# A change to a kernel

A Trainium2 kernel in Tile. Each change is traced through the code before it is run; then its result is given, and at the end why.

## The inputs

From the reference program:

~~~python
kernel_name = 'mk_gnn_resnorm_d1_gnn_r8_36cd62'
_drawn_inputs = setup_inputs
def setup_inputs(seed: int=0):
    np.random.seed(seed)
    _w = jnp.asarray
    def _rec_inputs():
        import jax
        import jax.numpy as jnp
        _gk = jax.random.key(seed)
        x = -0.000202 + 1 * jax.random.normal(jax.random.fold_in(_gk, 1), (12500, 128), jnp.float32)
        _s = jax.random.randint(jax.random.fold_in(_gk, 2), (100000,), 0, 12500, jnp.int32)
        _d = jax.random.randint(jax.random.fold_in(_gk, 3), (100000,), 0, 12500, jnp.int32)
        _loop = jnp.arange(12500, dtype=jnp.int32)
        src = jnp.concatenate([_s, _d, _loop])
        dst = jnp.concatenate([_d, _s, _loop])
        _o = jnp.argsort(dst, stable=True)
        src = src[_o]
        dst = dst[_o]
        edge_attr_128 = -4.21973e-05 + 0.999841 * jax.random.normal(jax.random.fold_in(_gk, 11), (212500, 128), jnp.float32)
        return (x, src, dst, edge_attr_128)
    x, src, dst, edge_attr_128 = _rec_inputs()
    def _L0_gnn_setup():
        import jax, jax.numpy as jnp
        import numpy as np
        NUM_HEADS = 8
        BN_EPS = 1e-05
        ATTN_EPS = 1e-06
        key = jax.random.key(seed)
        N, E, D = (6250, 75000, 128)
        ks = jax.random.split(key, 7)
        s = 1.0 / np.sqrt(D).astype(np.float32)
        return {'x': jax.random.normal(ks[0], (N, D), jnp.float32), 'edge_attr': jax.random.normal(ks[1], (E, D), jnp.float32), 'WQ': jax.random.normal(ks[2], (D, D), jnp.float32) * s, 'WK': jax.random.normal(ks[3], (D, D), jnp.float32) * s, 'WV': jax.random.normal(ks[4], (D, D), jnp.float32) * s, 'WE': jax.random.normal(ks[5], (D, D), jnp.float32) * s, 'bn_gamma': jnp.ones((D,), jnp.float32), 'bn_beta': jnp.zeros((D,), jnp.float32), 'edge_index': jax.random.randint(ks[6], (2, E), 0, N, dtype=jnp.int32)}
    _L0_gnn_all = _L0_gnn_setup()
    _L0_gnn_in = {k: v for k, v in _L0_gnn_all.items() if k in ('WQ', 'WK', 'WV', 'WE', 'bn_gamma', 'bn_beta')}
    del _L0_gnn_all
    return {'x': x, 'src': src, 'dst': dst, 'edge_attr_128': edge_attr_128, 'L0_gnn_WQ': _L0_gnn_in['WQ'], 'L0_gnn_WK': _L0_gnn_in['WK'], 'L0_gnn_WV': _L0_gnn_in['WV'], 'L0_gnn_WE': _L0_gnn_in['WE'], 'L0_gnn_bn_gamma': _L0_gnn_in['bn_gamma'], 'L0_gnn_bn_beta': _L0_gnn_in['bn_beta']}
def setup_inputs(seed=0):
    import zlib
    import numpy as np
    out = dict(_drawn_inputs(seed))
    spreads = {'L0_gnn_bn_gamma': (1.0, 0.2), 'L0_gnn_bn_beta': (0.0, 0.1)}
    factors = {}
    for name, (base, spread) in spreads.items():
        noise = np.random.default_rng([zlib.crc32(name.encode()), seed]).standard_normal(out[name].shape)
        drawn = base * np.exp(spread * noise) if base else spread * noise
        out[name] = jnp.asarray(drawn.astype(out[name].dtype))
    for name, factor in factors.items():
        out[name] = (out[name] * factor).astype(out[name].dtype)
    return out
~~~

## The kernel

This version passes the check below. Parts that the changes do not touch are left out, as marked.

~~~python
from contextlib import ExitStack
import concourse.bass as bass
import concourse.tile as tile
from concourse import mybir
from concourse.bass import ds
from concourse._compat import with_exitstack
F32 = mybir.dt.float32
BF16 = mybir.dt.bfloat16
U8 = mybir.dt.uint8
I32 = mybir.dt.int32
AF = mybir.ActivationFunctionType
OP = mybir.AluOpType
AX = mybir.AxisListType
ET = mybir.EngineType
P = 128
H = 8
DH = 16
W = P + H
G = 12
U = 6
B = 4
WN = 64
CH = 512
# ... lines 24 to 30 stand in the diff
SEC = RUN * U
RING = 1024
MARGIN = 64
PAD = 2 * MARGIN + WN
COLS = 108
LOAD = 12
V_LOAD = 12
# ... lines 38 to 44 stand in the diff
SP_ROWS = 24
FIRST_ROW = 6
ROW_LAG = 2
NSEM = 6
V_COLS = 54
V_PITCH = 80
# ... lines 51 to 57 stand in the diff
    sizes = [U] * n + [r] * (r > 0) + list(LAST)
    assert n > 1 and len(sizes) % 2 == 0
    starts = [sum(sizes[:g]) for g in range(len(sizes))]
    cuts = list(range(0, N - 64, CH)) + [N - 64, N]
    due = {}
    at = [t * N // T for t in starts]
    low = [max(0, a - MARGIN) for a in at]
    high = [min(N, a + MARGIN) for a in at]
    for j, c in enumerate(cuts[1:]):
        need = (c + (64 if c < N - CH else 24)) * T
        g = next((g for g, t in enumerate(starts) if t * N >= need), None)
        if g is not None:
            due.setdefault(g, []).append(j)
            low[g] = max(low[g], c)
    shift = [a // RING * RING - PAD + RING * wraps(a, b) for a, b in zip(low, high)]
    return sizes, starts, cuts, due, [float(a) for a in low + high + shift]
def wraps(low, high):
    return high + WN > (low // RING + 1) * RING
def col_plan(sizes):
    full = sizes.count(U) // 2
    groups, end = [], P
    while FIRST_COL + -(-end // COLS) - 1 + COL_LAG < full:
        groups.append(max(NX, FIRST_COL + -(-end // COLS) - 1 + COL_LAG))
        end += P
    assert sorted(set(groups)) == groups
    return groups
def row_plan(sizes):
    full, used = sizes.count(U) // 2, set()
    groups, end = [], P
    while True:
# ... lines 88 to 92 left out
        used.add(g)
        groups.append(g)
        end += P
def v_plan(sizes):
    full, used = sizes.count(U) // 2, set(row_plan(sizes))
    tiles, at, end = [], [], P
    while True:
        m = FIRST_COL + -(-end // V_COLS)
# ... lines 101 to 105 left out
        used.add(g)
# ... lines 107 to 131 left out
):
# ... lines 133 to 135 left out
    NW = dstb.shape[1]
    usizes, ustarts, cuts, due, bounds = plan(N, T)
    NG = NW // 2
    sizes = [usizes[2 * g] + usizes[2 * g + 1] for g in range(NG)]
    starts = [ustarts[2 * g] for g in range(NG)]
    NCH = len(cuts) - 1
    assert D == P and NW == len(usizes)
    PSUM = {"ps_e": 4, "ps_q": 2}
    ctx.enter_context(tc.manual_schedule())
    consts = ctx.enter_context(tc.tile_pool(name="consts", bufs=1))
# ... lines 146 to 150 left out
    wp = lps.enter_context(tc.tile_pool(name="work", bufs=2))
    tps = ExitStack()
    tab = tps.enter_context(tc.tile_pool(name="table", bufs=1))
    late = []
# ... lines 155 to 157 left out
    assert usizes[:2 * full] == [U] * (2 * full)
# ... lines 159 to 162 left out
    iota_ps, spare_ps = small_ps[:, 2 * P:3 * P], sum_ps[:, W + P:W + 2 * P]
    def exp_ps(g):
        c = 4 * P - (g % 2 + 1) * G * H
        return small_ps[:, c:c + G * H].rearrange("p (t h) -> p t h", h=H)
    nxg = min(NX, sum(k == G for k in sizes))
    SRC, REL = {}, {}
    def section(names, s, of):
        n = min(SEC, T - s * SEC)
        t = wp.tile([P, SEC], I32, name=names, bufs=2)
        if s:
            nc.sync.dma_start(t[:, :n], of[:, s * SEC:s * SEC + n])
        return t
    def load_section(s):
        SRC[s] = section("srcs", s, src)
        REL[s] = section("rel", s, dst)
    def part(secs, e, n):
        a = e % SEC
        assert a + n <= SEC
        return secs[e // SEC][:, a:a + n]
    load_section(0)
    nc.scalar.dma_start(SRC[0][:, :nxg * G], src[:, :nxg * G])
    w_kv = consts.tile([P, 2 * P], F32, name="w_kv")
    nc.sync.dma_start(w_kv[:, :P], wk)
    nc.sync.dma_start(w_kv[:, P:], wv)
    col_ids = consts.tile([P, 2 * PITCH], I32, name="col_ids")
    v_ids = consts.tile([P, 2 * V_PITCH], I32, name="v_ids")
    row_ids = consts.tile([P, 2 * R_PITCH], I32, name="row_ids")
    hx = consts.tile([P, N + P], F32, name="hx")
    hx8 = hx.bitcast(U8)
    loaded = [0]
    def load_xT(upto):
        while loaded[0] < min(upto, N):
            c = loaded[0]
            n = min(512 if c < 1024 else 1024, N - c)
# ... lines 197 to 204 stand in the diff
    def load_rest():
        nc.scalar.dma_start(base_i, bass.AP(tensor=dstb.tensor, offset=dstb.offset, ap=[[0, P], [1, NW]]))
        nc.scalar.dma_start(REL[0], dst[:, :SEC])
        nc.scalar.dma_start(w_q, wq)
        nc.scalar.dma_start(w_e, we)
        nc.scalar.dma_start(SRC[0][:, nxg * G:], src[:, nxg * G:SEC])
    def load_last():
        for j in (0, 1):
            fill_ring(j)
        load_col_ids()
        load_section(1)
        nc.sync.dma_start(gb[:, 0:1], gamma)
        nc.sync.dma_start(gb[:, 1:2], beta)
    def xt_tile():
        if late:
            return late[0].tile([P, 4, P], F32, name="xtl", bufs=1)
        return tab.tile([P, 4, P], F32, name="xt", bufs=2)
    io_i = xt_tile().bitcast(I32)[:, 0, :]
    nc.gpsimd.iota(io_i, pattern=[[1, P]], base=0, channel_multiplier=0)
    pi_i = consts.tile([P, 1], I32, name="pi_i")
    nc.gpsimd.iota(pi_i, pattern=[[0, 1]], base=0, channel_multiplier=1)
    nc.vector.tensor_copy(iota_ps, io_i)
    piota = consts.tile([P, 1], F32, name="piota")
    nc.vector.tensor_copy(piota, pi_i)
    ident = consts.tile([P, P], F32, name="ident")
    nc.vector.tensor_scalar(ident, iota_ps, piota, None, op0=OP.is_equal)
    wiota = consts.tile([P, 1], F32, name="wiota")
    nc.vector.tensor_copy(wiota[:WN], piota[:WN])
    nc.vector.tensor_scalar(wiota[WN:], piota[WN:], float(-WN), None, op0=OP.add)
    cent = consts.tile([P, P], F32, name="cent")
    nc.vector.tensor_scalar(cent, ident, -1.0 / P, None, op0=OP.add)
    ones = consts.tile([P, 1], F32, name="ones")
    nc.vector.memset(ones, 1.0)
    eps = consts.tile([P, 1], F32, name="eps")
    nc.vector.memset(eps, 1e-5)
    nc.vector.memset(hx[:, N:], 0.0)
    stats = consts.tile([P, NCH, 6], F32, name="stats")
    KV, XG, SLOT, PAIR = {}, {}, {}, {}
    free = list(range(NSLOT))
    pending = list(range(nxg, NG))
# ... lines 245 to 255 left out
    def gather(out, table, e, g=None):
        d = nc.gpsimd.indirect_dma_start(out=out, out_offset=None, in_=table,
                                         in_offset=bass.IndirectOffsetOnAxis(ap=part(SRC, e, 1), axis=0))
# ... lines 259 to 262 left out
    BY = {}
    def by(key, step):
        BY[key] = step
        return step
# ... lines 267 to 270 left out
    def pace(step):
        if queued:
            f, *a = queued.pop(0)
            tc.add_manual_dep(f(*a).ins, step.ins.name,
# ... lines 275 to 278 left out
    assert -(-tot // (2 * COLS)) <= P and LOAD <= ROOM and V_LOAD <= ROOM
    row_tiles = row_plan(usizes)
    tot_rows = len(row_tiles) * P
    assert row_tiles == sorted(row_tiles)
# ... lines 283 to 286 left out
    XV = {}
# ... lines 288 to 290 left out
    BY_ROW = {}
    XC = {}
    nc.vector.memset(col_ids, 0)
    def load_ids(to, n, first, total, batch=ROOM):
        two = to.rearrange("p (k n) -> p k n", k=2)
        m, rest = divmod(total, 2 * n)
        for p, j, k, c, w in ((0, 0, m, 2, n), (m, 0, 1, 1, min(rest, n)), (m, 1, 1, 1, rest - n)):
            for b, a in enumerate(range(0, w, batch)):
# ... lines 299 to 305 left out
        load_ids(row_ids, SP_ROWS, tot, tot_rows, LOAD)
        load_ids(v_ids, V_COLS, tot + tot_rows, tot_v, V_LOAD)
    def addresses():
        nc.vector.tensor_scalar(row_ids, row_ids, 8 * P, None, op0=OP.mult)
        for ids in (col_ids, v_ids):
            nc.vector.tensor_scalar(ids, ids, 4, HX, op0=OP.mult, op1=OP.add)
    def whole_words(at, start, last):
        return at.with_bounds(min_val=start, max_val=start + 4 * last, guaranteed_mod_val=0, out_of_modulus=4)
    def load_at(engine, ids, q, pitch, k, n, of):
        at, n = q % 2 * pitch + k * ROOM, min(of, n - k * of)
        _, offs = nc.values_load_multi_w_load_instructions(
            ids[q // 2:q // 2 + 1, at:at + n], engines=(engine,), min_val=HX,
            max_val=HX + 4 * (N - 1), skip_runtime_bounds_check_because="node ids")
        return [o.with_bounds(min_val=HX, max_val=HX + 4 * (N - 1), guaranteed_mod_val=0, out_of_modulus=4)
                for o in offs]
    def column(at):
        return hx8[:, ds(at - HX, 4)].bitcast(F32)
    OFFV = {}
    def load_v(g, k):
        q = g - FIRST_COL
        if 0 <= q < -(-tot_v // V_COLS):
            OFFV[g, k] = load_at(ET.DVE, v_ids, q, V_PITCH, k, V_COLS, V_LOAD)
    def fetch_v(g, k, a=0, n=V_LOAD):
        offs = OFFV.get((g, k), ())[a:a + n]
# ... lines 330 to 336 stand in the diff
        q = g - FIRST_COL
        if 0 <= q < -(-tot // COLS):
            OFFS[g, k] = load_at(ET.Activation, col_ids, q, PITCH, k, COLS, LOAD)
    def fetch_cols(g, k):
# ... lines 341 to 347 stand in the diff
        return col_tiles[q // P - 1] if 0 < q // P <= len(col_tiles) and q % P < COLS else None
    def fetch_rows(g):
        q = g - FIRST_ROW
        if not 0 <= q < -(-tot_rows // SP_ROWS):
            return
        for b, c in enumerate(range(0, SP_ROWS, LOAD)):
            at, n = q % 2 * R_PITCH + b * ROOM, min(LOAD, SP_ROWS - c)
            _, offs = nc.values_load_multi_w_load_instructions(
                row_ids[q // 2:q // 2 + 1, at:at + n], engines=(ET.SP,), min_val=0,
                max_val=(N - 1) * 8 * P, skip_runtime_bounds_check_because="node ids")
            fetch_some(range(q * SP_ROWS + c, tot_rows), offs)
    def fetch_some(rs, offs):
        for r, off in zip(rs, offs):
            k = r // P
            if r % P == 0:
                BY_ROW[k] = late[0].tile([P, 2 * P], F32, name="byrow", bufs=2)
            d = nc.sync.dma_start(BY_ROW[k][r % P:r % P + 1, :].bitcast(U8), kvb[ds(off, 8 * P)].unsqueeze(0))
            d.then_inc(rows_in[k % NSEM], 16)
            tc.no_tile_sem_insts.add(d.ins.name)
            tc.add_to_no_dep_group(f"rows{k}", d.ins)
    def rows_out(g):
        k = (g - FIRST_ROW - ROW_LAG + 1) * SP_ROWS // P - 1
        if 0 <= k < len(row_tiles) and g == FIRST_ROW + -(-P * (k + 1) // SP_ROWS) - 1 + ROW_LAG:
            w = nc.scalar.wait_ge(rows_in[k % NSEM], 16 * P * (k // NSEM + 1))
            tc.declare_fence(w.ins, group=f"rows{k}")
            step = nc.scalar.activation(KV[row_tiles[k]](U - 1, U, 0, 2 * P)[:, 0, :], BY_ROW[k], AF.Copy)
            tc.declare_no_dep(step.ins, group=f"rows{k}", reason="the semaphore of the rows")
    PAIRS = {}
    def cols_mm(g, v=False):
        t = XV[v_at.index(g)] if v and g in v_at else XC[col_tile(g)] if not v and col_tile(g) is not None else None
# ... lines 378 to 417 left out
    def turn_x(g, a, act=None):
        XT[g, a] = xt_tile()
# ... lines 420 to 422 left out
        evac(XT[g, a], ps, act)
    def project(g, a, ps_kv, act=None):
        for c in (0, 2):
            ps = ps_kv()
            for j in (0, 1):
                nc.tensor.matmul(ps[:, j, :], XT[g, a][:, c + j, :], w_kv, start=True, stop=True)
            evac(KV[g](a + c, a + c + 2, 0, 2 * P), ps, act)
        if a == G - B and (g % 2 or g == nxg - 1):
            free.append(PAIR[g // 2])
            load_kv()
    def within(f, g):
        return f(g) if 0 <= g < NG else None
    runs = []
    for w, k in enumerate(usizes):
        if runs and runs[-1][2] == k and runs[-1][1] - runs[-1][0] < RUN:
            runs[-1][1] = w + 1
        else:
            runs.append([w, w + 1, k])
    def rel(e, n):
        return part(REL, e, n).bitcast(F32)
    def vw(r, as_int=False):
        a = part(REL, ustarts[r[0]], (r[1] - r[0]) * r[2])
        return (a if as_int else a.bitcast(F32)).rearrange("p (g k) -> p g k", k=r[2])
# ... lines 446 to 458 stand in the diff
    def fill_ring(j):
        c, n = j * CH, min(CH, N - j * CH)
        nc.sync.dma_start(in_ring(c, n), xT[:, c:c + n])
    def keep_h(j):
        if j < NY - 2:
            nc.sync.dma_start(hT[:, j * CH:(j + 1) * CH], in_ring(j * CH, CH))
# ... lines 465 to 484 stand in the diff
        nc.vector.tensor_sub(lim[:, :NW - 1], base_f[:, 1:], base_f[:, :NW - 1])
        nc.vector.memset(lim[:, NW - 1:], float(P))
        of = lim.rearrange("p (g h) -> p g h", h=2)
        for h in (0, 1):
            r = slice(h * WN, (h + 1) * WN)
            nc.vector.tensor_scalar(keep[r], of[r, :, h], wiota[r], None, op0=OP.is_gt)
        nc.vector.memset(carry[:WN], 0.0)
        nc.vector.tensor_scalar(carry[WN:], of[WN:, :, 1], wiota[WN:], None, op0=OP.is_equal)
        nc.vector.tensor_scalar(lim, lim, WN - 0.5, None, op0=OP.min)
    def place(r, later=None):
        nc.vector.tensor_copy(vw(r), vw(r, True))
        nc.vector.tensor_tensor(vw(r), vw(r), bc(base_f, r), op=OP.subtract)
        n = (r[1] - r[0]) // 2
        if n:
            t = wp.tile([P, RUN // 2], F32, name="ends", bufs=2)
            a = [v.rearrange("p (g h) k -> p g h k", h=2)[:, :, 0, r[2] - 1]
                 for v in (vw(r)[:, :2 * n, :], bc(lim, [r[0], r[0] + 2 * n, r[2]]))]
            ENDS.extend(t[:, i:i + 1] for i in range(n))
            nc.vector.tensor_tensor(t[:, :n], *a, op=OP.is_equal)
        end = ustarts[r[0]] + (r[1] - r[0]) * r[2]
        for t in range(ustarts[r[0]], end, P // G * G):
            n = min(P // G * G, end - t)
            steps = [(turn_places, t, n), (store_places, t, n)]
# ... lines 508 to 512 left out
    def turn_places(t, n):
        of = rel(t, n)
        if t + n <= full * G:
            assert t % G == n % G == 0
            turned_of = xt_tile()[:, 0, :]
# ... lines 518 to 521 left out
    def store_places(t, n):
        row = wp.tile([P, P], U8, name="relrow", bufs=2)
# ... lines 524 to 527 left out
        else:
            assert t >= full * G
# ... lines 530 to 539 left out
    def load_quad(q):
        t = late[0].tile([P, RQ, U * P], U8, name="rbq", bufs=2)
# ... lines 542 to 546 left out
    def load_rel(g):
        if g // RQ in quads:
            return
        RB[g] = wp.tile([P, U * P], U8, name="rb", bufs=2)
# ... lines 551 to 554 left out
    mv = consts.tile([P, 2], F32, name="mv")
    ab = consts.tile([P, 2], F32, name="ab")
    flat = stats.rearrange("p c k -> p (c k)")
    NPRE = NCH - 3
    pre = consts.tile([P, 3], F32, name="pre")
    nc.vector.memset(pre[:, 0:1], 1.0)
    npre = consts.tile([P, 3], F32, name="npre")
# ... lines 562 to 566 left out
    def norm_scale(at=0):
        nc.vector.bn_aggr(mv, flat[:, at:])
        nc.scalar.activation(ab[:, 0:1], mv[:, 1:2], AF.Sqrt, bias=eps)
        nc.vector.reciprocal(ab[:, 0:1], ab[:, 0:1])
# ... lines 571 to 574 left out
    warm = consts.tile([P, 1], F32, name="warm")
    bad_i = consts.tile([1, 1], I32, name="bad_i")
    def check(i):
        if i < len(runs):
            tmp = xt_tile().rearrange("p a b -> p (a b)")[:, :RUN * U] \
                .rearrange("p (g k) -> p g k", k=U)
            r = runs[i]
            v = tmp[:, :r[1] - r[0], :r[2]]
            nc.vector.tensor_tensor(v, vw(r), bc(lim, r), op=OP.is_gt)
            n, k = (r[1] - r[0]) // 2 * 2 or 1, max(1, r[2] - 1)
            if r[0] % 2 == 0 and r[2] > 1:
                first = [a[:, :n].rearrange("p (a b) k -> p a b k", b=min(n, 2))[:, :, 0, :k]
                         for a in (v, vw(r), bc(lim, r))]
                nc.vector.tensor_tensor(*first, op=OP.is_ge)
            else:
                assert r[1] - r[0] == 1
            nc.vector.scalar_tensor_tensor(v, vw(r), 0.0, v, op0=OP.is_lt, op1=OP.add,
                                           accum_out=bad[:, i:i + 1])
        elif i == len(runs):
            t = wp.tile([P, 1], F32, name="bad1", bufs=1)
            nc.vector.tensor_reduce(t, bad, axis=AX.X, op=OP.add)
# ... lines 596 to 602 left out
    assert B4 == CH
# ... lines 604 to 619 left out
    EA, OH, OT, XW, BASE, MSG, OS, AT, AGG = ({} for _ in range(9))
    def nt(g):
        return sizes[g]
    def halves(g):
        return [(0, usizes[2 * g]), (usizes[2 * g], nt(g))]
    def banks(g):
        if nt(g) == G:
            return FULL_BANKS
        return [(name, range(a, b), kind * (b - a)) for name, kind in (("ps_e", "e"), ("ps_q", "q"))
                for a, b in halves(g)]
    def load(i):
        EA[i] = wp.tile([P, G, P], F32, name="ea", bufs=2)
        nc.sync.dma_start(EA[i].rearrange("p a b -> p (a b)")[:, :nt(i) * P],
                          eaT[:, starts[i] * P:(starts[i] + nt(i)) * P])
    def project_main(g):
        part = [table_tile(3 * (g % 2) + a) for a in range(G // B)]
        KV[g] = lambda a, b, c, n=P: part[a // B][:, a % B:a % B + b - a, c:c + n]
        for a in range(0, G, B):
            project(g, a, lambda: turned().rearrange("p (a b) d -> p a (b d)", b=2), True)
    def load_base(g):
        if g not in BASE and g < NG:
            n = 2 if g % 2 == 0 and g + 1 < NG else 1
            _, at = nc.values_load_multi_w_load_instructions(
                base_at[0:1, 2 * g:2 * (g + n)], engines=(ET.Activation,), min_val=HX, max_val=HX + 4 * N,
                skip_runtime_bounds_check_because="node ids")
            at = [whole_words(a, HX, N) for a in at]
            for k in range(n):
# ... lines 647 to 653 stand in the diff
        n, m = usizes[2 * g], usizes[2 * g + 1]
        k = n + m
        t = wp.tile([P, G * WN + 1], F32, name="oh", bufs=3)
        one = t[:, :k * WN].rearrange("p (a b) -> p a b", b=WN)
        OH[g] = [one[:, j, :] for j in range(k)] + [ENDS[g] if g < len(ENDS) else t[:, G * WN:]]
        r = rel(starts[g], k)
        if g >= len(ENDS):
            assert g == NG - 1
            nc.vector.tensor_tensor(OH[g][k], r[:, n - 1:n], lim[:, 2 * g:2 * g + 1], op=OP.is_equal)
        by(("one", g), nc.vector.tensor_tensor(one, iota_ps[:, None, :WN].to_broadcast([P, k, WN]),
                                               r[:, :, None].to_broadcast([P, k, WN]), op=OP.is_equal))
    def turned_onehot(g):
        OT[g] = wp.tile([P, U * P], F32, name="ot", bufs=2)
        if usizes[2 * g] == usizes[2 * g + 1] == U:
            by(("ot", g), nc.vector.tensor_scalar(OT[g], RB[g], wiota, None, op0=OP.is_equal))
        else:
            for h in (0, 1):
                r, m = slice(h * WN, (h + 1) * WN), usizes[2 * g + h] * P
                nc.vector.tensor_scalar(OT[g][r, :m], RB[g][r, :m], wiota[r], None, op0=OP.is_equal)
    PQ, QS = {}, {}
    def q_mm(g):
        PQ[g] = sum_ps[:, W:W + P]
        return nc.tensor.matmul(PQ[g], XW[g], w_q, start=True, stop=True)
    def q_out(g):
        QS[g] = wp.tile([P, P], F32, name="qs", bufs=2)
        nc.scalar.activation(QS[g], PQ[g], AF.Copy, scale=0.25)
    BANK, FACTOR = {}, {}
    def eh_mm(g):
        BANK[g] = []
        for name, tiles, kinds in banks(g):
            BANK[g].append(psp.tile([P, B, P], F32, name=name, bufs=PSUM[name]))
            for k, (j, kind) in enumerate(zip(tiles, kinds)):
# ... lines 686 to 695 left out
    SENT, PARTS = {}, {}
    SS, RZ = {}, {}
# ... lines 698 to 701 left out
    def in_runs(g, tiles):
        runs = [[tiles[0], tiles[0] + 1]]
        for j in tiles[1:]:
            if j == runs[-1][1] and (g in SLOT or j % B):
                runs[-1][1] += 1
            else:
                runs.append([j, j + 1])
        return runs
    def products(g, which=None):
        for i, (_, tiles, _) in enumerate(banks(g)):
            if which is not None and i not in which:
                continue
            by_k, runs = BANK[g][i][:, :len(tiles), :], in_runs(g, tiles)
            if g in SLOT and len(runs) == 2:
                (a, b), (c, d) = runs
                n = b - a
                assert c - a == G // 2 and d - c == n
                kv = KV[g](0, G, 0).rearrange("p (h t) d -> p h t d", h=2)[:, :, a:b, :]
                step = nc.vector.tensor_tensor(kv, kv, by_k.rearrange("p (h t) d -> p h t d", h=2), op=OP.mult)
            else:
                k = 0
                for a, b in runs:
                    kv = KV[g](a, b, 0)
                    step = nc.vector.tensor_tensor(kv, kv, by_k[:, k:k + b - a, :], op=OP.mult)
                    k += b - a
            PARTS.setdefault(g, []).append(step)
    def scores(g, h=None):
        if not h:
            SS[g] = wp.tile([P, G, H], F32, name="s", bufs=1)
        for a, b in ranges(g, h):
            step = nc.vector.tensor_reduce(SS[g][:, a:b, :], KV[g](a, b, 0).rearrange("p t (h d) -> p t h d", d=DH),
                                           axis=AX.X, op=OP.add)
        PARTS.setdefault(g, []).append(step)
    def clip_exp(g, h=None):
        a, b = (0, nt(g)) if h is None else halves(g)[h]
        if not h:
            MSG[g] = wp.tile([P, G, W], F32, name="msg", bufs=2)
# ... lines 739 to 741 left out
        nc.scalar.activation(MSG[g][:, a:b, P:], s, AF.Exp)
    def message(g, h=None):
        for a, b in ranges(g, h):
            step = nc.vector.tensor_tensor(
                MSG[g][:, a:b, :P].rearrange("p t (h d) -> p t h d", d=DH),
                KV[g](a, b, P).rearrange("p t (h d) -> p t h d", d=DH),
                exp_ps(g)[:, a:b, :, None].to_broadcast([P, b - a, H, DH]), op=OP.mult)
        SENT[g] = step
        if g in SLOT and h != 0:
            if g >= nxg:
                tc.declare_fence(step.ins, group=f"kv{g}")
            free.append(SLOT[g])
            load_kv()
    def gather_sum(g):
        AGG[g] = sum_ps[:, :W]
        n, m = usizes[2 * g:2 * g + 2]
        assert min(n, m) > 1
        for j in range(max(n, m)):
            if j == min(n, m) - 1:
                if g:
                    nc.tensor.matmul(AGG[g][0:1, :], carry[:, g - 1:g], OS[g - 1], start=False, stop=False)
                nc.tensor.matmul(AGG[g][WN:WN + 1, :], OH[g][n + m], MSG[g][:, n - 1, :], start=False, stop=False)
            for h, k in ((0, n), (1, m)):
                if j < k:
# ... lines 766 to 778 stand in the diff
            AT[g].rearrange("p (h d) -> p h d", d=DH), OS[g][:, :P].rearrange("p (h d) -> p h d", d=DH),
            keep[:, g:g + 1], RZ[g][:, :, None].to_broadcast([P, H, DH]), op0=OP.mult, op1=OP.mult))
    NEW = {}
    def add_x(g):
        NEW[g] = ps = (psp.tile([P, 4, P], F32, name="ps_q", bufs=2)[:, 0, :] if NG - 3 <= g < NG - 1 else
                       small_ps[:, P:2 * P] if g >= NG - 4 else sum_ps[:, W + P:W + 2 * P])
        nc.tensor.matmul(ps, AT[g], ident, start=True, stop=False)
        return nc.tensor.matmul(ps, ident, XW[g], start=False, stop=True)
    AT_RING = {}
    def load_ring(g):
        if g not in AT_RING and g < NG:
            n = 2 if g % 2 == 0 and g + 1 < NG else 1
            _, at = nc.values_load_multi_w_load_instructions(
                ring_i[0:1, 2 * g:2 * (g + n)], engines=(ET.Activation,), min_val=RX,
                max_val=RX + 4 * (2 * PAD + RING - WN), skip_runtime_bounds_check_because="clipped")
            at = [whole_words(a, RX, 2 * PAD + RING - WN) for a in at]
            for k in range(n):
                AT_RING[g + k] = at[2 * k:2 * k + 2]
    def x_out(g, hs=(0, 1)):
        load_ring(g)
        for h in hs:
            w, at, new = 2 * g + h, AT_RING[g][h], NEW[g][:, h * WN:(h + 1) * WN]
            if wraps(low[w], high[w]):
                at = whole_words(nc.s_assert_within(at, RX, RX + 4 * (2 * PAD - WN),
                                                    skip_runtime_bounds_check_because="clipped"),
                                 RX, 2 * PAD - WN)
                nc.scalar.activation(ring8[:, 4 * RING:][:, ds(at - RX, 4 * WN)].bitcast(F32), new, AF.Copy)
            nc.scalar.activation(ring8[:, ds(at - RX, 4 * WN)].bitcast(F32), new, AF.Copy)
    def bn_part(j):
        nc.vector.bn_stats(stats[:, j, :], in_ring(cuts[j], cuts[j + 1] - cuts[j]))
        done.add(j)
# ... lines 810 to 814 left out
    def table_rows(b):
        t = table_tile(b // 4)
        for q in range(b, min(b + 4, NB), 2):
# ... lines 818 to 822 left out
                    hx[:, (q + i) * P:(q + i) * P + n]
                nc.tensor.matmul(ps[:n, i, :], at, w_kv, start=True, stop=True)
            fl = min(m, N // P - q)
            if fl:
                step = evac(t[:, q - b:q - b + fl, :], ps[:, :fl, :])
            if fl < m:
                nc.vector.tensor_copy(t[:n, q - b + fl, :], ps[:n, fl, :])
        full = min(4, N // P - b)
        if full == 4:
            nc.sync.dma_start(kvd[b * P:(b + 4) * P, :].rearrange("(p c) d -> p c d", c=4), t)
        elif full > 0:
            nc.sync.dma_start(kvd[b * P:(b + full) * P, :].rearrange("(c p) d -> p c d", p=P), t[:, :full, :])
        if b + 4 > N // P and N % P:
            r0 = N // P * P
            nc.sync.dma_start(kvd[r0:N, :], t[:N - r0, N // P - b, :])
        while len(queued) > max(0, nxg * G - 11 - 12 * (b // 4 + 1) // 5):
            pace(step)
    NQ = -(-NB // 4)
    early = min(EARLY, nxg)
    piece = {}
    for k in range(G // B * early):
        piece.setdefault(3 + k * (NQ - 4) // (G // B * early), []).append((k // (G // B), B * (k % (G // B))))
    steps = [[(locate,)], [(place, runs[0])], [(locate_ring,)], [(q_mm, 0), (q_out, 0)],
             [(load_rel, 0)], [(load, 0)], [(load_rel, 1)], [], [], [], [(turned_onehot, 0)],
# ... lines 847 to 853 stand in the diff
        load_xT((q + 5) * 4 * P)
        if q == 2:
            load_rest()
        for g, a in piece.get(q, []):
            if a == 0:
                i = free.pop(0)
                kv_view(g, (i, slot(i)))
            turn_x(g, a)
        table_rows(4 * q)
        for g, a in piece.get(q, []):
            project(g, a, wide)
        k = q - first_step
        if 0 <= k < len(steps):
            for f, *a in steps[k]:
                f(*a)
    while queued:
        f, *a = queued.pop(0)
        f(*a)
    table[0] = True
    load_kv()
    load(1)
    load_rel(2)
    eh_mm(0)
    qe_mm(0)
    for k in (1, 2):
# ... lines 879 to 886 stand in the diff
    steady[0] = True
    def bn_parts(a, b):
        for w in range(a, b):
            for j in due.get(w, []):
                bn_part(j)
                keep_h(j)
    AHEAD = [0, 1, 2, 3, 4, 5, 6, 12, 18]
    BANKS = ["ps_e", "ps_e", "ps_e", "ps_e", "ps_q", "ps_q", "ps_a", "ps_m"]
    def blocks(i):
        n = width(i)
        return [(k, min(P, n - k * P)) for k in range(-(-n // P))]
    def part_of_x(i, ps):
        for k, m in blocks(i):
            nc.tensor.matmul(ps[:m, k, :], old(i)[:, k * P:k * P + m], cent, start=(k == 0), stop=False)
    PX = {}
    def ahead(i):
        if i in AHEAD:
            r = BANKS[i % len(BANKS)]
            PX[i] = psp.tile([P, 4, P], F32, name=r, bufs=BANKS.count(r))
            part_of_x(i, PX[i])
    def within_checks(g):
        for i in checks.get(g, []):
            check(i)
    def share(g):
        denom(g)
        recip(g)
        attn(g)
    for g in range(NG - 2):
        within(load_rel, g + 3)
        if (g + 6) % RQ == 0 and (g + 6) // RQ in quads:
            load_quad((g + 6) // RQ)
        fetch_rows(g)
        within(load, g + 2)
        within(products, g)
        cols_mm(g, True)
        cols_mm(g)
        load_v(g, 1)
        bn_parts(2 * g - 9, 2 * g - 7)
        fetch_v(g, 0, 0, 2)
        within(scores, g)
        load_v(g, 2)
        fetch_v(g, 0, 2, 2)
        for k in range(EXP_AT):
            if k:
                load_cols(g, k)
            fetch_cols(g, k)
            if k == 0:
                cols_out(g, True)
                cols_out(g)
# ... lines 936 to 947 stand in the diff
        if late_x:
            for a in range(0, G, B):
                turn_x(g + 1, a, True)
            project_main(g + 1)
        within(eh_mm, g + 1)
        within(qe_mm, g + 1)
        paced = g >= LATE + 4
        if not paced:
            issue()
        else:
# ... lines 958 to 964 stand in the diff
        fetch_v(g, 2)
        within(message, g)
        load_v(g, 4)
        load_v(g + 1, 0)
# ... lines 969 to 975 stand in the diff
                load_cols(g + 1, 0)
        rows_out(g)
        fetch_v(g, 3)
        fetch_v(g, 4)
        within(add_x, g - 3)
        within(q_mm, g + 3)
        within(gather_sum, g - 1)
        if g >= 3:
            x_out(g - 3, (0,))
# ... lines 985 to 997 stand in the diff
        for i, r in enumerate(runs):
            if i and g == placed[i]:
                place(r, placing)
        place_step(turn_places)
        within_checks(g)
        while free and todo and todo[0] in done and not pending:
            load_x()
        if g == NG - 3:
            assert done >= set(range(NPRE))
            norm_first()
        if g == LATE - 1:
            tps.close()
            late.append(tps.enter_context(tc.tile_pool(name="late", bufs=1)))
        if g == LATE - 2:
            free.append(NSLOT)
            load_kv()
    last = NG - 1
    g = last - 1
    bn_parts(2 * g - 9, 2 * g - 7)
    within_checks(g)
# ... lines 1018 to 1025 stand in the diff
    issue()
    eh_mm(last)
    gather_sum(g - 1)
    x_out(g - 3)
    sums_out(g - 1)
    products(g, (3, 4, 5))
    qe_mm(last)
    add_x(g - 2)
    scores(g)
    clip_exp(g)
    x_out(g - 2)
    ahead(0)
    share(g - 1)
    message(g, 0)
    message(g, 1)
    while todo:
        load_x()
    gather_sum(g)
    sums_out(g)
    onehot(last)
    products(last, (0, 2))
    scores(last, 0)
    clip_exp(last, 0)
    products(last, (1, 3))
# ... lines 1050 to 1085 left out
    def last_stage(fin, bank, PX):
# ... lines 1087 to 1093 left out
        def residual(i):
# ... lines 1095 to 1101 left out
            if i in on_vector:
                nc.vector.scalar_tensor_tensor(y, h, ab[:, 0:1], x_i, op0=OP.mult, op1=OP.add)
            else:
                t = fin.tile([P, B4], F32, name="ah", bufs=2)[:, :n]
                t = by4(t) if i in by_four else t
                nc.gpsimd.tensor_scalar(t, h, ab[:, 0:1], ab[:, 1:2], op0=OP.mult, op1=OP.add)
                nc.gpsimd.tensor_tensor(y, t, x_i, op=OP.add)
# ... lines 1109 to 1119 left out
        def centred(i):
# ... lines 1121 to 1133 left out
            elif full or i in on_vector:
# ... lines 1135 to 1144 left out
        def variance(p):
# ... lines 1146 to 1149 left out
            for h, i in sorted(enumerate(p), key=lambda e: e[1] not in by_reduce):
                if i in by_reduce:
                    sq4 = fin.tile([P, 4, P], F32, name="sq4", bufs=2)
                    nc.scalar.activation(sq4, PY[i], AF.Square, scale=P ** -0.5)
                    nc.vector.tensor_reduce(v[:, h, :, 0], sq4, axis=AX.X, op=OP.add)
# ... lines 1155 to 1160 left out
        def scaled(p):
            v = V[p[0]]
            nc.vector.reciprocal(spread(p), spread(p))
            o = fin.tile([P, 2, 4, P], F32, name="o")
            for h, i in enumerate(p):
# ... lines 1166 to 1191 left out
    with tc.tile_pool(name="fin", bufs=3) as fin:
        last_stage(fin, lambda i: psp.tile([P, 4, P], F32, name=BANKS[i % 8], bufs=BANKS.count(BANKS[i % 8])), PX)
    pps.close()
    with tc.If(flag[0] != 0):
# ... lines 1196 to 1200 left out
        with tc.tile_pool(name="fin", bufs=3) as fin, \
                tc.tile_pool(name="fps", bufs=8, space=bass.MemoryType.PSUM) as fps:
            last_stage(fin, lambda i: fps.tile([P, 4, P], F32, name="ps_y", bufs=8), {})
def any_order(tc, N, T, hx, xT, src, dst, eaT, w_q, w_e, kvd, dram, ident, stats, cuts):
# ... lines 1205 to 1207 left out
    acc = dram.tile([NB * P + P, W], F32, name="acc")
    with tc.tile_pool(name="ao", bufs=1) as ap, \
            tc.tile_pool(name="ao_ps", bufs=1, space=bass.MemoryType.PSUM) as pp:
        nc.sync.dma_start(hx[:, :N], xT)
        zero = ap.tile([P, W], F32, name="zero")
# ... lines 1213 to 1224 left out
        si = ap.tile([P, 1], I32, name="si")
        di = ap.tile([P, 1], I32, name="di")
# ... lines 1227 to 1230 left out
        ac = ap.tile([P, W], F32, name="ac1")
        sel = ap.tile([P, P], F32, name="sel")
        s = ap.tile([P, H], F32, name="s1")
        msg = ap.tile([P, W], F32, name="msg1")
        with tc.For_i(0, T) as t:
# ... lines 1236 to 1238 left out
            nc.gpsimd.indirect_dma_start(out=kv, out_offset=None, in_=kvd,
                                         in_offset=bass.IndirectOffsetOnAxis(ap=si[:, :1], axis=0))
            nc.gpsimd.indirect_dma_start(out=qe, out_offset=None, in_=qd,
                                         in_offset=bass.IndirectOffsetOnAxis(ap=di[:, :1], axis=0))
            nc.gpsimd.indirect_dma_start(out=ac, out_offset=None, in_=acc,
                                         in_offset=bass.IndirectOffsetOnAxis(ap=di[:, :1], axis=0))
# ... lines 1245 to 1252 left out
            nc.vector.tensor_reduce(s, qe.rearrange("p (h d) -> p h d", d=DH), axis=AX.X, op=OP.add)
            nc.vector.tensor_scalar(s, s, 5.0, -5.0, op0=OP.min, op1=OP.max)
            nc.scalar.activation(msg[:, P:], s, AF.Exp)
            nc.vector.tensor_tensor(
                msg[:, :P].rearrange("p (h d) -> p h d", d=DH), kv[:, P:].rearrange("p (h d) -> p h d", d=DH),
                msg[:, P:, None].to_broadcast([P, H, DH]), op=OP.mult)
            sm = pp.tile([P, W], F32, name="ps_s")
            nc.tensor.matmul(sm, sel, msg, start=True, stop=True)
            nc.vector.tensor_add(ac, ac, sm)
            nc.gpsimd.indirect_dma_start(out=acc, out_offset=bass.IndirectOffsetOnAxis(ap=di[:, :1], axis=0),
                                         in_=ac, in_offset=None)
        for b in range(NB):
            n = min(P, N - b * P)
            a = ap.tile([P, W], F32, name="a", bufs=2)
            nc.sync.dma_start(a, acc[b * P:(b + 1) * P, :])
            r = ap.tile([P, H], F32, name="r", bufs=2)
            nc.vector.tensor_scalar(r, a[:, P:], 1e-6, None, op0=OP.add)
            nc.vector.reciprocal(r, r)
            at = ap.tile([P, P], F32, name="at1", bufs=2)
            nc.vector.tensor_tensor(
                at.rearrange("p (h d) -> p h d", d=DH), a[:, :P].rearrange("p (h d) -> p h d", d=DH),
                r[:, :, None].to_broadcast([P, H, DH]), op=OP.mult)
# ... lines 1275 to 1279 left out
def lay_out(x, src, dst, edge_attr_128, L0_gnn_WQ, L0_gnn_WK, L0_gnn_WV, L0_gnn_WE, L0_gnn_bn_gamma,
# ... lines 1281 to 1294 left out
    return {
# ... lines 1296 to 1298 left out
        "rsrc": np.ascontiguousarray(np.concatenate(rsrc, axis=1)),
# ... lines 1300 to 1308 left out
def kernel(**inputs):
# ... lines 1310 to 1317 left out
    args.append(nc.dram_tensor("out", (N, P), F32, kind="ExternalOutput").ap())
# ... lines 1319 to 1322 left out
~~~

## The check

Each version is built for the chip and then run in the instruction-level simulator with its race detector on. The run must end, and the outputs must be finite and agree with the reference within bounds. A version can fail by a data race, a semaphore race, a deadlock, NaN or inf, wrong values, a read of memory that it has not written, or a refusal by the build. The simulator fills memory that was never written with NaN and refuses most reads of bytes that still belong to an earlier tile. Tile gives a tile its slot at its first write; tiles of one tag take their slots in the order in which the code first writes them, while other ready work may be reordered; a deadlock over slots is found when the kernel is built.

## Change 1, to the kernel above

~~~diff
--- before.py
+++ after.py
@@ -24,7 +24,7 @@
 NSLOT = 5
 NX = 6
 EARLY = 3
-RUN = 32
+RUN = 28
 ROWS = P
 LATE = 6
 RQ = 4
@@ -38,7 +38,7 @@
 ROOM = 16
 R_PITCH = 32
 PITCH = 144
-FIRST_COL = 6
+FIRST_COL = 3
 COL_LAG = 3
 EXP_AT = 3
 WINDOW_AT = 5
@@ -51,7 +51,7 @@
 HX = 19584
 FULL_BANKS = [("ps_e", (0, 1, 2, 3), "eeee"), ("ps_e", (4, 5, 6, 7), "qqee"), ("ps_e", (8, 9, 10, 11), "eeqq"),
               ("ps_e", (4, 5, 10, 11), "eeee"), ("ps_q", (0, 1, 2, 3), "qqqq"), ("ps_q", (6, 7, 8, 9), "qqqq")]
-RX = 78688
+RX = 77568
 LAST = [3, 2]
 def plan(N, T):
     n, r = divmod(T - sum(LAST), U)
@@ -197,8 +197,10 @@
             nc.sync.dma_start(hx[:, c:c + n], xT[:, c:c + n])
             loaded[0] += n
     load_xT(1024)
-    base_i = consts.tile([P, NW], I32, name="base_i")
-    base_at = consts.tile([1, NW], I32, name="base_at")
+    lim = consts.tile([P, NW], F32, name="lim")
+    base_i = lim.bitcast(I32)
+    both_at = consts.tile([33, NW], I32, name="both_at")
+    base_at, ring_i = both_at[0:1], both_at[32:33]
     w_q = consts.tile([P, P], F32, name="w_q")
     w_e = consts.tile([P, P], F32, name="w_e")
     gb = consts.tile([P, 2], F32, name="gb")
@@ -330,7 +332,7 @@
         for r, off in zip(range((g - FIRST_COL) * V_COLS + k * V_LOAD + a, tot_v), offs):
             t = r // P
             if t not in XV:
-                XV[t] = late[0].tile([P, P], F32, name="xv", bufs=2)
+                XV[t] = wp.tile([P, P], F32, name="xv", bufs=2)
             nc.vector.tensor_copy(XV[t][:, r % P:r % P + 1], column(off))
     OFFS = {}
     def load_cols(g, k):
@@ -341,7 +343,7 @@
         for r, off in zip(range((g - FIRST_COL) * COLS + k * LOAD, tot), OFFS.get((g, k), ())):
             t = col_tiles[r // P]
             if t not in XC:
-                XC[t] = late[0].tile([P, P], F32, name="xc", bufs=3)
+                XC[t] = wp.tile([P, P], F32, name="xc", bufs=2)
             nc.scalar.activation(XC[t][:, r % P:r % P + 1], column(off), AF.Copy)
     def col_tile(g):
         q = (g - FIRST_COL) * COLS
@@ -446,13 +448,11 @@
     def bc(a, r):
         return a[:, r[0]:r[1], None].to_broadcast([P, r[1] - r[0], r[2]])
     base_f = consts.tile([P, NW], F32, name="base_f")
-    lim = consts.tile([P, NW], F32, name="lim")
     keep = consts.tile([P, NG], F32, name="keep")
     carry = consts.tile([P, NG], F32, name="carry")
     bad = consts.tile([P, len(runs) + 1], F32, name="bad")
     low, high, shift = (bounds[k * NW:(k + 1) * NW] for k in range(3))
     ring = consts.tile([P, 2 * PAD + RING], F32, name="ring")
-    ring_i = consts.tile([1, NW], I32, name="ring_i")
     ring8 = ring.bitcast(U8)
     def in_ring(c, n):
         return ring[:, PAD + c % RING:PAD + c % RING + n]
@@ -465,20 +465,20 @@
             fill_ring(j + 2)
     def locate_ring():
         def line(k):
-            t = xt_tile().rearrange("p a b -> p (a b)")[0:1, :NW]
+            t = xt_tile().rearrange("p a b -> p (a b)")[32:33, :NW]
             if k < 3:
                 nc.sync.dma_start(t, thr[:, k * NW:(k + 1) * NW])
             return t
         assert NW <= 4 * P
         at, by = line(0), line(1)
-        nc.vector.tensor_tensor(at, at, base_f[0:1, :], op=OP.max)
+        nc.vector.tensor_tensor(at, at, base_f[32:33, :], op=OP.max)
         nc.vector.tensor_tensor(at, at, by, op=OP.min)
         by = line(2)
         nc.vector.tensor_tensor(ring_i, at, by, op=OP.subtract)
         nc.vector.tensor_scalar(ring_i, ring_i, 4, RX, op0=OP.mult, op1=OP.add)
-        nc.vector.tensor_tensor(at, at, base_f[0:1, :], op=OP.not_equal)
+        nc.vector.tensor_tensor(at, at, base_f[32:33, :], op=OP.not_equal)
         nc.vector.memset(bad[:, len(runs):], 0.0)
-        nc.vector.tensor_reduce(bad[0:1, len(runs):], at, axis=AX.X, op=OP.add)
+        nc.vector.tensor_reduce(bad[32:33, len(runs):], at, axis=AX.X, op=OP.add)
     def locate():
         nc.vector.tensor_copy(base_f, base_i)
         nc.vector.tensor_scalar(base_at, base_i[0:1, :], 4, HX, op0=OP.mult, op1=OP.add)
@@ -647,7 +647,7 @@
                 BASE[g + k] = at[2 * k:2 * k + 2]
     def q_window(g):
         load_base(g)
-        XW[g] = wp.tile([P, P], F32, name="xw", bufs=8)
+        XW[g] = wp.tile([P, P], F32, name="xw", bufs=7)
         for h in (0, 1):
             nc.scalar.activation(XW[g][:, h * WN:(h + 1) * WN], hx8[:, ds(BASE[g][h] - HX, 4 * WN)].bitcast(F32), AF.Copy)
     def onehot(g):
@@ -766,13 +766,21 @@
                     by(("sum", g), nc.tensor.matmul(AGG[g][h * WN:(h + 1) * WN], OH[g][h * n + j],
                                                     MSG[g][:, h * n + j, :], start=(j == 0), stop=(j == k - 1)))
     def sums_out(g):
-        OS[g] = wp.tile([P, W], F32, name="os", bufs=2)
+        if g % 2 == 0:
+            OS_PAIR[g] = wp.tile([P, 2, W], F32, name="os", bufs=2)
+        OS[g] = OS_PAIR[g - g % 2][:, g % 2, :]
         nc.scalar.activation(OS[g], AGG[g], AF.Copy)
-    def denom(g):
-        RZ[g] = wp.tile([P, H], F32, name="rz", bufs=2)
-        nc.vector.tensor_scalar(RZ[g], OS[g][:, P:], 1e-6, None, op0=OP.add)
-    def recip(g):
-        nc.vector.reciprocal(RZ[g], RZ[g])
+    OS_PAIR, RZ_PAIR = {}, {}
+    def denom(g, n=1):
+        e, a = g - g % 2, g % 2
+        if e not in RZ_PAIR:
+            RZ_PAIR[e] = wp.tile([P, 2, H], F32, name="rz", bufs=2)
+        for k in range(n):
+            RZ[g + k] = RZ_PAIR[e][:, a + k, :]
+        nc.vector.tensor_scalar(RZ_PAIR[e][:, a:a + n, :], OS_PAIR[e][:, a:a + n, P:], 1e-6, None, op0=OP.add)
+    def recip(g, n=1):
+        rz = RZ_PAIR[g - g % 2][:, g % 2:g % 2 + n, :]
+        nc.vector.reciprocal(rz, rz)
     def attn(g):
         AT[g] = wp.tile([P, P], F32, name="at", bufs=2)
         by(("at", g), nc.vector.scalar_tensor_tensor(
@@ -847,7 +855,7 @@
              [(turned_onehot, 1)]]
     first_step = NQ - len(steps) - 5
     assert first_step > 3 and max(piece) < first_step + 14
-    windows = {first_step + 2: (0, 1), first_step + 8: (2, 3)}
+    windows = {first_step + 2: (0, 1), first_step + 8: (2,)}
     for q in range(NQ):
         for w in windows.get(q, ()):
             q_window(w)
@@ -879,8 +887,8 @@
         q_mm(k)
         q_out(k)
     onehot(0)
-    placed = {i: max(4, r[0] // 2 - 12) for i, r in enumerate(runs)}
-    checks = {NG // 8: [0], NG - 6: [len(runs)]}
+    placed = {i: max(4, r[0] // 2 - 11) for i, r in enumerate(runs)}
+    checks = {NG // 14: [0], NG - 6: [len(runs)]}
     for i in range(1, len(runs)):
         checks.setdefault(placed[i] + 2, []).append(i)
     assert max(placed.values()) + 2 < NG - 6
@@ -936,12 +944,15 @@
         within(clip_exp, g)
         load_cols(g, EXP_AT)
         within(turned_onehot, g + 2)
-        if g >= 2:
-            denom(g - 2)
-            fetch_v(g, 0, 4, 4)
-            recip(g - 2)
-            fetch_v(g, 0, 8, 4)
-            attn(g - 2)
+        pair = g % 2 and g >= 3
+        if pair:
+            denom(g - 3, 2)
+        fetch_v(g, 0, 4, 4)
+        if pair:
+            recip(g - 3, 2)
+        fetch_v(g, 0, 8, 4)
+        if g >= 3:
+            attn(g - 3)
         fetch_v(g, 1)
         place_step(store_places)
         late_x = g + 1 < nxg and g + 1 not in SLOT
@@ -958,7 +969,7 @@
             issue(G)
         within(onehot, g + 1)
         if paced:
-            for step in (SENT[g - 1], *PARTS[g], BY["at", g - 2], BY["one", g + 1], *((BY["ot", g + 2],) if ("ot", g + 2) in BY else ()),
+            for step in (SENT[g - 1], *PARTS[g], BY["at", g - 3], BY["one", g + 1], *((BY["ot", g + 2],) if ("ot", g + 2) in BY else ()),
                          BY["exp", g]):
                 pace(step)
         load_v(g, 3)
@@ -969,7 +980,7 @@
         for k in range(EXP_AT, -(-COLS // LOAD)):
             fetch_cols(g, k)
             if k == WINDOW_AT:
-                within(q_window, g + 4)
+                within(q_window, g + 3)
             if (k + 1) * LOAD < COLS:
                 load_cols(g, k + 1)
             else:
@@ -985,13 +996,14 @@
         within(q_out, g + 3)
         if g >= 3:
             x_out(g - 3, (1,))
-        if g % 2:
-            load_base(g + 5)
-        elif g >= 2:
+        if g % 2 == 0:
+            load_base(g + 4)
+        if g % 2 == 0 and g >= 2:
             load_ring(g - 2)
         within(sums_out, g - 1)
-        if g == 2:
+        if g == FIRST_COL - 3:
             load_last()
+        if g == FIRST_COL - 2:
             addresses()
         if g % (RUN // 2) == 2 and g > 2 and (g // (RUN // 2) + 1) * SEC < T:
             load_section(g // (RUN // 2) + 1)
@@ -1018,8 +1030,10 @@
     within_checks(last)
     flag = [nc.values_load(bad_i[0:1, 0:1], min_val=0, max_val=1 << 20,
                            skip_runtime_bounds_check_because="a count")]
-    denom(g - 2)
-    recip(g - 2)
+    assert NG % 2 == 1
+    denom(g - 3, 2)
+    recip(g - 3, 2)
+    attn(g - 3)
     products(g, (0, 1, 2))
     attn(g - 2)
     add_x(g - 3)
~~~

### Trace

1. The hunks, in order.
- Constants: `RUN` 32→28 (so `SEC` 192→168), `FIRST_COL` 6→3, `RX` 78688→77568.
- `base_i` becomes a bitcast of `lim`, which is allocated earlier. `base_at` and `ring_i` become partitions 0 and 32 of `both_at`.
- `xv` and `xc` move from pool `late` to `wp`; `xc` drops to 2 slots.
- `locate_ring` works on partition 32.
- `xw` goes 8→7 slots, preload is windows 0 to 2, and the loop loads `g + 3`.
- `os` and `rz` become pair tiles; `denom`/`recip` run for two groups on odd g; `attn` is for g-3.
- `placed`, `checks`, the `load_base` timing and the `load_last`/`addresses` timing change.
- The tail handles the pair 134, 135.

2. Sizes. There are 212500 edges, so T = 1661 tiles if packed full. T-5 = 1656 = 6·276, so NW = 278, NG = 139 and `full` = 138. `assert NG % 2 == 1` holds. As a cross-check, one [*, 278] int32 row is 1112 bytes, padded to 1120, and 78688-77568 = 1120.

3. Does `ring` really sit 1120 bytes lower? Before it stood base_i, base_at, base_f, lim, keep, carry, bad; now lim, both_at, base_f, keep, carry, bad. One row is gone. `bad` has 9+2+1 = 12 columns before and 10+2+1 = 13 now, both padded to 64 bytes. RX agrees.

4. Aliasing of `base_i` with `lim`. Does a reader of base_i come after the overwrite? `locate` reads it in `tensor_copy(base_f, base_i)` and in the base_at line. `tensor_sub(lim[:, :NW - 1], ...)` comes later on the same engine and reads base_f only. Tile tracks the overlap through the bitcast. No later base_i reader is printed.

5. `locate_ring` on partition 32. Outputs and inputs (`at`, `by`, `base_f[32:33]`, `ring_i`) all start at 32, so the two-SBUF-input VectorE operations have equal start quadrants, as the Trainium skill's VectorE page advises. base_f is broadcast over all partitions, so row 32 holds the same values. `bad[32:33, len(runs):]` is covered by the memset of the column first. `check` accumulates per partition in all rows and reduces `bad` whole; the cross-partition line is left out, but it has to serve every row. The third `line` takes the slot of `by`, free after the min.

6. `FIRST_COL` = 3. Are ids ready before use? `load_last` runs at g=0 and `addresses` at g=1; `load_v(g + 1, 0)` and `load_cols(g + 1, 0)` first do work at g=2 for group 3. Ready. `late` does not exist before the end of g=5, but `xc` and `xv` now come from `wp`. Rows still start at 6, after `late`.

7. Is the target KV present? The first column tile ends at 128: cols_mm at g = 3+2 = 5, target 3+2-1+3 = 7. Three early groups take three of five slots; groups 6 and 7 get theirs inside the loop, from messages 0 and 1. Present. The body of cols_mm is left out. Column tiles number 111, so 14208/216 gives 66 rows, within 128.

8. `xc` with 2 slots. Tile k is read at 3+ceil(128(k+1)/108), and tile k+2 starts at 3+floor(128(k+2)/108), never earlier. When equal, `cols_mm(g)` stands before `fetch_cols` in the iteration, and PE needs no later Activation write of that tile. No cycle.

9. `xw` with 7 slots. Iteration g writes XW[g+3] before `add_x(g - 3)` reads XW[g-3]: live are g-3..g+3, exactly 7. XW[g-4] was read in iteration g-1. `q_mm(g + 3)` follows `q_window(g + 3)` in the same iteration. At g=0 it is window 3, and BASE[3] came with window 2's pair load. load_base(4) ends g=0, for windows 4 and 5 at g=1, 2. At g=134 load_base(138) loads one group, used at 135.

10. `os` and `rz` pairs. At g=3, `denom(0, 2)` reads OS 0 and 1; sums_out(1) ran at g=2. attn(0) follows at g=3, attn(1) at g=4, with add_x(g-3) after each. Pair 4 is first written by sums_out(4) at g=5, after attn(1) at g=4. Two slots suffice, for `rz` too.

11. Tail, g=137. Loop iteration 135 did denom(132, 2); 136 did attn(133), sums_out(135). The tail does denom(134, 2), attn(134), attn(135), then add_x(134): AT has two slots, and 132, 133 were consumed. sums_out(136) takes pair 132's slot. share(136) makes a new rz pair with n=1 and reads only half 0; group 137 later fills half 1. Nothing unwritten is read.

12. `RUN` = 28. Runs are 14 groups; 168 splits as 120+48 in `place`, both multiples of 12. Section 2 loads at g=16 into section 0's slot, whose last group is 13; check 0 is at 139//14 = 9, before that. Run 2 is placed at 17, after its load. Middle: section 5 loads at 58, placed at 59, first group 70. Last: section 9 loads at 114, placed at 115; tiles 1512..1660 fit. Runs 10 and 11 are placed at 127, and 129 < 133 meets the assert.

13. Quads of four groups now straddle runs. Is quad 3 (groups 12 to 15) complete when loaded at g=6? Run 1 is placed at 4, first chunk stored at 5. For run i the quad may start at 14i-2 and load at 14i-8, while the first 120 tiles are stored at 14i-10. In time. `ends` of run i are replaced at 14i+17, after their last use at 14i+14.

14. Space while the table pool lives: xc+xv +2048, os +1088, rz +64; xw -512, base_i -1120, ring_i -1120, sections 4·96 = -384. Net +64 bytes per partition. The total cannot be formed from the printed lines.

15. Forecast: no ordering or liveness fault is found. The riskiest new access is the seven-slot XW, closed by `add_x(g - 3)` freeing before the next window; the straddling quads are closed by the placement at 14i-11. The remaining doubts are the 64 bytes and unprinted bodies such as cols_mm. A pass is expected.

Verdict before the run: it passes the check (chance of passing: 80 in 100).

### Result

The version passed the check.

## Why change 1 passed

A near version deadlocked:

~~~text
DeadlockException: Deadlock detected!
Tile rel_11048 (needed by I-11049, InstDMACopy from kernel.py::173) is waiting for a slot of tag 'rel' (without tag= or offset=, a tile's tag is its name) of pool 'work' (bufs=2); all of that tag's slots are held by rel_1340, rel_81.
If the tiles on a line above must be live at the same time, raise bufs= for their tag or give some of them another tag.
  line 1332, in kernel: with tile.TileContext(nc) as tc:
~~~

From that version to this one:

~~~diff
--- before.py
+++ after.py
@@ -52,5 +52,5 @@
 FULL_BANKS = [("ps_e", (0, 1, 2, 3), "eeee"), ("ps_e", (4, 5, 6, 7), "qqee"), ("ps_e", (8, 9, 10, 11), "eeqq"),
               ("ps_e", (4, 5, 10, 11), "eeee"), ("ps_q", (0, 1, 2, 3), "qqqq"), ("ps_q", (6, 7, 8, 9), "qqqq")]
-RX = 78688
+RX = 77568
 LAST = [3, 2]
 def plan(N, T):
@@ -856,5 +856,5 @@
     first_step = NQ - len(steps) - 5
     assert first_step > 3 and max(piece) < first_step + 14
-    windows = {first_step + 2: (0, 1), first_step + 8: (2, 3)}
+    windows = {first_step + 2: (0, 1), first_step + 8: (2,)}
     for q in range(NQ):
         for w in windows.get(q, ()):
@@ -889,5 +889,5 @@
     onehot(0)
     placed = {i: max(4, r[0] // 2 - 11) for i, r in enumerate(runs)}
-    checks = {NG // 8: [0], NG - 6: [len(runs)]}
+    checks = {NG // 14: [0], NG - 6: [len(runs)]}
     for i in range(1, len(runs)):
         checks.setdefault(placed[i] + 2, []).append(i)
@@ -1002,6 +1002,7 @@
             load_ring(g - 2)
         within(sums_out, g - 1)
-        if g == 2:
+        if g == FIRST_COL - 3:
             load_last()
+        if g == FIRST_COL - 2:
             addresses()
         if g % (RUN // 2) == 2 and g > 2 and (g // (RUN // 2) + 1) * SEC < T:
~~~

The easiest thing to break was the two-slot `rel` tag. `RUN` = 28 makes a section 14 groups long, so `g % (RUN // 2) == 2` with `g > 2` loads section 2 first at g = 16. That load takes the slot of section 0, so no reader of section 0 may be written, on its engine, behind work that needs the new tile. One reader is `check(0)`, which reads `vw(r)` of the first run.

In this version `checks = {NG // 14: [0], ...}` puts it at 139 // 14 = 9, and the last one-hot of section 0, for group 13, is built at g = 12.

The near version kept `NG // 8`, which is 17. There the load at g = 16 waits for a slot whose release needs a check written one iteration later. The message shows this wait: a `rel` tile is waiting while `rel_1340` and `rel_81` hold both slots, likely sections 1 and 0.

Before the change `RUN` = 32 put the load at g = 18, and the same check at 17 preceded it. The deciding rule is the slot rule together with the written order that `tc.manual_schedule()` keeps on each engine: a tag's next tile needs an earlier one released once all its slots are held, and a check written behind work that needs the new tile cannot go ahead of it. The slot wait is confirmed by the message.

The XW count holds too: seven live windows, g-3 to g+3, fill `bufs=7`. The near version's other differences stay not run, because its build stopped.

On a chip. No chip run of this version is shown, and a pass in the simulator leaves that open.

The trace in hindsight. Step 12 decided it: section 2 loads at g=16 into section 0's slot, and check 0 stands at 9. That is exactly the line the near version lacks. Steps 8 to 11 close the rotating tags `xc`, `xw`, `os` and `rz`.

No step here is shown to be false by the printed code, the message or the run.

Step 7 rested on the left-out body of `load_kv` for which groups get the freed slots. Its count of three of five slots also leaves out the slots of `PAIR`, which `project` gives back with `free.append(PAIR[g // 2])`. Step 13 rested on the left-out `place_step` for when a chunk is stored. Step 14 recounts to +64 bytes but could not form the total. The passing run settles that the space fits, and for the simulator that those unprinted bodies raise no fault.

To carry over. When a change shortens the period at which a double-buffered section is reloaded, recompute the iteration of every reader of the section being replaced, including checks scheduled by a separate constant such as `NG // 8`, and confirm each one stands before the reload.
